# A change to a kernel

A Trainium2 kernel in Tile for eight cores. Each change is traced through the code before it is run; then its result is given, and at the end why.

## The inputs

From the reference program:

~~~python
kernel_name = 'mk_perceiver_d1_seqx_r2_4997ce'
~~~

The reference program's inputs, by name, type and shape, before any split over the cores:

~~~text
x: bfloat16 [1, 256, 512]
ctx_1024: bfloat16 [1, 25088, 512]
L0_xattn_Wq: bfloat16 [128, 512]
L0_xattn_bq: bfloat16 [128]
L0_xattn_Wk: bfloat16 [128, 512]
L0_xattn_bk: bfloat16 [128]
L0_xattn_Wv: bfloat16 [512, 512]
L0_xattn_bv: bfloat16 [512]
L0_attn_W_kv_down: bfloat16 [512, 128]
L0_attn_W_k_up: bfloat16 [128, 512]
L0_attn_W_v_up: bfloat16 [128, 512]
L0_attn_W_q: bfloat16 [512, 512]
L0_attn_W_q_rope: bfloat16 [512, 32]
L0_attn_W_k_rope: bfloat16 [128, 32]
L0_attn_W_o: bfloat16 [512, 512]
L0_ffn_gate_w: bfloat16 [8, 512]
L0_ffn_wg: bfloat16 [8, 512, 128]
L0_ffn_wu: bfloat16 [8, 512, 128]
L0_ffn_wd: bfloat16 [8, 128, 512]
~~~

## The kernel

This version passes the check below.

~~~python
import contextlib
import numpy as np
import ml_dtypes
import concourse.bass as bass
import concourse.tile as tile
from concourse import mybir
F32 = mybir.dt.float32
BF = mybir.dt.bfloat16
U32 = mybir.dt.uint32
ALU = mybir.AluOpType
ACT = mybir.ActivationFunctionType
AX = mybir.AxisListType
N_CORES = 8
S_LOC = 3136
NT = 25
BATCHES = [(0, 3), (3, 6), (6, 11), (11, 16), (16, 21), (21, 25)]
GROUPS = [list(range(8))]
EPS = 1e-5
def input_shard_spec():
    return {"ctx_1024": (None, ("core_a", "core_b", "hbm"), None)}
def _bf(a):
    return np.ascontiguousarray(a).astype(ml_dtypes.bfloat16)
def _tables():
    ident = np.eye(128, dtype=np.float32)
    sel = np.zeros((128, 16), np.float32)
    sel[np.arange(128), np.arange(128) % 16] = 1.0
    half = np.zeros((128, 1), np.float32)
    half[:64] = 1.0
    common = np.concatenate([ident, sel, np.ones((128, 1), np.float32), half], axis=1)
    inv = 1.0 / 10000.0 ** (np.arange(0, 32, 2, dtype=np.float64) / 32)
    fr = np.outer(np.arange(256), inv)
    cos, sin = np.cos(fr), np.sin(fr)
    cs = np.ones((8, 128, 3, 32), np.float32)
    mask = np.zeros((8, 32, 256), np.float32)
    for r in range(8):
        t = slice(32 * r, 32 * r + 32)
        c, s = np.tile(cos[t].T, (2, 1)), np.tile(sin[t].T, (2, 1))
        cs[r, :, 1] = np.concatenate([c, s, c, s])
        cs[r, :, 2] = np.concatenate([c, c, s, s])
        mask[r] = np.where(np.arange(256)[None, :] > 32 * r + np.arange(32)[:, None], -1e30, 0.0)
    rep = np.tile(np.eye(32, dtype=np.float32), (1, 4))
    blkd = np.stack([np.kron(np.eye(4), np.ones((32, 32))), np.tile(np.eye(32), (4, 4))], axis=1)
    return _bf(blkd.reshape(128, 256)), _bf(common), cs.reshape(8, 128, 96), _bf(mask), _bf(rep)
def kernel(tc, ins, outs):
    nc = tc.nc
    blkd_np, common_np, cs_np, mask_np, rep_np = _tables()
    blkd_d = nc.inline_tensor(blkd_np, name="k_blkd")
    common_d = nc.inline_tensor(common_np, name="k_common")
    cs_d = nc.inline_tensor(cs_np, name="k_cs")
    mask_d = nc.inline_tensor(mask_np, name="k_mask")
    rep_d = nc.inline_tensor(rep_np, name="k_rep")
    iota_d = nc.inline_tensor(np.tile(np.arange(8, dtype=np.uint32), (32, 1)), name="k_iota")
    pid = nc.gpsimd.partition_id()
    x_in = ins["x"][0]
    ctx_in = ins["ctx_1024"][0]
    with (
        tc.tile_pool(name="w", bufs=1) as wp,
        tc.tile_pool(name="ct", bufs=3) as ctp,
        tc.tile_pool(name="kt", bufs=6) as ktp,
        tc.tile_pool(name="zt", bufs=4) as ztp,
        tc.tile_pool(name="ps", bufs=1, space=bass.MemoryType.PSUM) as ps,
        contextlib.ExitStack() as late,
        tc.manual_schedule(engines={nc.tensor.engine, nc.vector.engine, nc.scalar.engine}),
    ):
        kstack = contextlib.ExitStack()
        psk = kstack.enter_context(tc.tile_pool(name="psk", bufs=1, space=bass.MemoryType.PSUM))
        xs = wp.tile([128, 2, 512], BF, name="xs")
        wk = wp.tile([128, 512], BF, name="wk")
        wq = wp.tile([128, 512], BF, name="wq")
        common = wp.tile([128, 146], BF, name="common")
        bqk = wp.tile([128, 2], BF, name="bqk")
        ctx = wp.tile([128, NT, 512], BF, name="ctx")
        ident = common[:, 0:128]
        sel = common[:, 128:144]
        ones1 = common[:, 144:145]
        ones64 = common[:, 145:146]
        def act_set(name):
            tc.keep_in_program_order(nc.scalar.preload_act_table_set(name))
        xv = x_in.rearrange("(s j i) d -> j s i d", s=8, j=2, i=16)
        ctx_v = ctx_in[0:3072, :].rearrange("(p t) d -> p t d", t=24)
        nc.sync.dma_start(out=xs[:, 0, :], in_=xv[0])
        nc.scalar.dma_start(out=xs[:, 1, :], in_=xv[1])
        nc.sync.dma_start(out=wk[:], in_=ins["L0_xattn_Wk"][:, :])
        nc.scalar.dma_start(out=common[:], in_=common_d[:, :])
        nc.sync.dma_start(out=ctx[:, 0:3, :], in_=ctx_v[:, 0:3, :])
        nc.scalar.dma_start(out=wq[:], in_=ins["L0_xattn_Wq"][:, :])
        act_set("natural_log_exp_and_others")
        with nc.allow_non_contiguous_dma(reason="bias column"):
            nc.gpsimd.dma_start(out=bqk[:, 0:1], in_=ins["L0_xattn_bq"][:].unsqueeze(1))
            nc.gpsimd.dma_start(out=bqk[:, 1:2], in_=ins["L0_xattn_bk"][:].unsqueeze(1))
        warm = wp.tile([128, 512], BF, name="warm")
        nc.vector.memset(warm[:], 0.0)
        nc.gpsimd.memset(ctx[64:128, 24, :], 0.0)
        for lo, hi in BATCHES[1:]:
            nc.sync.dma_start(out=ctx[:, lo : min(hi, 24), :], in_=ctx_v[:, lo : min(hi, 24), :])
            if hi == 16:
                nc.sync.dma_start(out=ctx[0:64, 24, :], in_=ctx_in[3072:3136, :])
        pwarm = ps.tile([128, 512], F32, tag="u0", name="pwarm")
        for _ in range(7):
            nc.tensor.matmul(pwarm[:], lhsT=warm[:, 0:128], rhs=warm[:], start=True, stop=True)
        epst = wp.tile([128, 2], F32, name="epst")
        nc.gpsimd.memset(epst[:, 0:1], EPS)
        nc.gpsimd.memset(epst[:, 1:2], float(np.log(0.125)))
        st = wp.tile([128, 2, 6], F32, name="st")
        mv = wp.tile([128, 2, 2], F32, name="mv")
        rs = wp.tile([128, 2], F32, name="rs")
        xn = wp.tile([128, 2, 512], BF, name="xn")
        for j in range(2):
            nc.vector.bn_stats(st[:, j, :], xs[:, j, :])
        for j in range(2):
            nc.vector.bn_aggr(mv[:, j, :], st[:, j, :])
        nc.scalar.activation(rs[:], mv[:, :, 1], ACT.Ln, bias=epst[:, 0:1])
        nc.scalar.activation(rs[:], rs[:], ACT.Exp, scale=-0.5)
        for j in range(2):
            nc.vector.tensor_scalar(xn[:, j, :], xs[:, j, :], mv[:, j, 0:1], rs[:, j : j + 1], ALU.subtract, ALU.mult)
        bqkf = wp.tile([128, 2], F32, name="bqkf")
        nc.gpsimd.tensor_copy(bqkf[:], bqk[:])
        wkt = wp.tile([128, 16, 128], BF, name="wkt")
        wkv5 = wk[:].rearrange("e (b i p) -> e b p i", b=8, i=32, p=2)
        for qt in range(4):
            pt = ps.tile([128, 4, 128], BF, tag=("z0", "z1", "u1", "z0")[qt], name="ptk")
            for q in range(4):
                n = qt * 4 + q
                for a in range(4):
                    nc.tensor.transpose(pt[32 * a : 32 * a + 32, q, :], wkv5[:, n // 2, n % 2, :], ident)
            nc.scalar.copy(wkt[:, qt * 4 : qt * 4 + 4, :], pt[:])
        wqt = wp.tile([128, 4, 128], BF, name="wqt")
        xnt = wp.tile([128, 4, 256], BF, name="xnt")
        ptq = ps.tile([128, 4, 128], BF, tag="u0", name="ptq")
        for c in range(4):
            nc.tensor.transpose(ptq[:, c, :], wq[:, c * 128 : (c + 1) * 128], ident)
        ptx = []
        for j in range(2):
            pt = ps.tile([128, 4, 128], BF, tag=("z1", "u1")[j], name="ptx")
            for c in range(4):
                nc.tensor.transpose(pt[:, c, :], xn[:, j, c * 128 : (c + 1) * 128], ident)
            ptx.append(pt)
        act_set("sigmoid_and_others")
        kpt = [None] * 6
        ctxt = [None] * 6
        def tr_batch(g):
            lo, hi = BATCHES[g]
            w = hi - lo
            t = ctp.tile([128, 5, 256], F32, tag="ctxt", name="ctxt")
            ctxt[g] = t
            nc.vector.transpose(
                t[:, 0:w, :].rearrange("p t d -> p (t d)"), ctx[:, lo:hi, :].rearrange("p t d -> p (t d)").bitcast(F32)
            )
        def kp_batch(g):
            w = BATCHES[g][1] - BATCHES[g][0]
            pk = psk.tile([128, 4, 512], F32, tag="kp", name="pk")
            v = ctxt[g][:, 0:w, :].rearrange("p t d -> p (t d)").bitcast(BF).rearrange("p (t b j q) -> p t b j q", t=w, b=8, j=32, q=2)
            for b in range(8):
                for par in range(2):
                    for a in range(4):
                        nc.tensor.matmul(
                            pk[:, a, 0 : w * 32],
                            lhsT=wkt[32 * a : 32 * a + 32, b * 2 + par, :],
                            rhs=v[32 * a : 32 * a + 32, :, b, :, par],
                            start=(b == 0 and par == 0),
                            stop=(b == 7 and par == 1),
                        )
            kt = ktp.tile([128, 5, 4, 32], BF, tag="kpt", name="kpt")
            kpt[g] = kt
            nc.scalar.activation(
                kt[:, 0:w].rearrange("e t a j -> e a t j"),
                pk[:, :, 0 : w * 32].rearrange("e a (t j) -> e a t j", t=w),
                ACT.Identity,
                bias=bqkf[:, 1:2],
            )
        batch_of = {t: g for g, (lo, hi) in enumerate(BATCHES) for t in range(lo, hi)}
        pairs = [(t, min(2, NT - t)) for t in range(0, NT, 2)]
        zsum = wp.tile([128, 512], F32, name="zsum")
        nc.gpsimd.memset(zsum[:], 0.0)
        scale = 1.0 / np.sqrt(128.0)
        LAST = len(pairs) - 2
        def z_pair(n):
            t0, w = pairs[n]
            pz = ps.tile([128, 2, 256], F32, tag=f"z{n % 2}", name="pz")
            for q in range(w):
                g = batch_of[t0 + q]
                nc.tensor.matmul(
                    pz[:, q, :], lhsT=kpt[g][:, t0 + q - BATCHES[g][0], :, :].rearrange("e a j -> e (a j)"), rhs=qpt[:], start=True, stop=True
                )
            zt = ztp.tile([128, 2, 256], BF, tag="z", name="zt")
            nc.scalar.activation(zt[:, 0:w, :], pz[:, 0:w, :], ACT.Sigmoid, scale=scale)
            if n < LAST:
                nc.gpsimd.tensor_tensor(zsum[:], zsum[:], zt[:].rearrange("p a q -> p (a q)"), ALU.add)
            return zt
        pu = [None, None]
        def u_mm(t, zt, m):
            nc.tensor.matmul(pu[m][:], lhsT=zt[:, t % 2, m * 128 : (m + 1) * 128], rhs=ctx[:, t, :], start=(t == 0), stop=(t == NT - 1))
        def u_pair(n, zt):
            for q in range(pairs[n][1]):
                for m in range(2):
                    u_mm(pairs[n][0] + q, zt, m)
        def load(name, src, shape, eng):
            t = wp.tile(shape, BF, name=name)
            eng.dma_start(out=t[:], in_=src)
            return t
        xo = wp.tile([128, 512], BF, name="xo")
        nc.gpsimd.memset(xo[:], 0.0)
        nc.gpsimd.dma_start(out=xo[0:32, :], in_=x_in[bass.ds(pid * 32, 32), :])
        wv = load("wv", ins["L0_xattn_Wv"].rearrange("(c p) d -> p c d", p=128), [128, 4, 512], nc.sync)
        bvb = load("bvb", ins["L0_xattn_bv"][:].unsqueeze(0).to_broadcast([128, 512]), [128, 512], nc.sync)
        wkvd = wp.tile([128, 4, 128], BF, name="wkvd")
        nc.sync.dma_start(out=wkvd[:], in_=ins["L0_attn_W_kv_down"].rearrange("(p c) d -> p c d", p=128))
        wqr = load("wqr", ins["L0_attn_W_q_rope"].rearrange("(p c) d -> p c d", p=128), [128, 4, 32], nc.sync)
        wkr = load("wkr", ins["L0_attn_W_k_rope"][:, :], [128, 32], nc.sync)
        wku = load("wku", ins["L0_attn_W_k_up"][:, :], [128, 512], nc.sync)
        gw = load("gw", ins["L0_ffn_gate_w"][:, :], [8, 512], nc.sync)
        wo = load("wo", ins["L0_attn_W_o"].rearrange("(c p) d -> p c d", p=128), [128, 4, 512], nc.sync)
        wqq = load("wqq", ins["L0_attn_W_q"].rearrange("(p c) d -> p c d", p=128), [128, 4, 512], nc.sync)
        wvu = load("wvu", ins["L0_attn_W_v_up"][:, :], [128, 512], nc.sync)
        wg = load("wg", ins["L0_ffn_wg"].rearrange("e (p c) d -> p e c d", p=128), [128, 8, 4, 128], nc.sync)
        wu = load("wu", ins["L0_ffn_wu"].rearrange("e (p c) d -> p e c d", p=128), [128, 8, 4, 128], nc.sync)
        wd = load("wd", ins["L0_ffn_wd"].rearrange("e p h -> p e h"), [128, 8, 512], nc.sync)
        cs = wp.tile([128, 3, 32], F32, name="cs")
        nc.gpsimd.dma_start(out=cs[:], in_=cs_d[bass.ds(pid, 1), :, :].rearrange("o p (k r) -> (o p) k r", k=3))
        iota = wp.tile([32, 8], U32, name="iota")
        nc.gpsimd.dma_start(out=iota[:], in_=iota_d[:, :])
        onesm = wp.tile([128, 128], BF, name="onesm")
        nc.gpsimd.memset(onesm[:], 1.0)
        meanm = wp.tile([128, 128], BF, name="meanm")
        nc.gpsimd.memset(meanm[:], 1.0 / 512.0)
        qrt = wp.tile([128, 4, 32], BF, name="qrt")
        blkd = wp.tile([128, 2, 128], BF, name="blkd")
        nc.gpsimd.dma_start(out=blkd[:].rearrange("p k n -> p (k n)"), in_=blkd_d[:, :])
        oh = wp.tile([128, 8], BF, name="oh")
        nc.gpsimd.memset(oh[:], 0.0)
        dg3 = wp.tile([128, 32], BF, name="dg3")
        rept = wp.tile([32, 128], BF, name="rept")
        nc.gpsimd.dma_start(out=rept[:], in_=rep_d[:, :])
        mask = wp.tile([32, 256], BF, name="mask")
        nc.gpsimd.dma_start(out=mask[:], in_=mask_d[bass.ds(pid, 1), :, :].rearrange("o p k -> (o p) k"))
        wrot = wp.tile([128, 4, 2, 4, 32], BF, name="wrot")
        nc.gpsimd.tensor_copy(wrot[:, :, 1, 0:2, :], wqr[:].unsqueeze(2).to_broadcast([128, 4, 2, 32]))
        nc.gpsimd.tensor_scalar(
            wrot[:, :, 1, 2:4, 0:16], wqr[:, :, 16:32].unsqueeze(2).to_broadcast([128, 4, 2, 16]), -1.0, None, ALU.mult
        )
        nc.gpsimd.tensor_copy(wrot[:, :, 1, 2:4, 16:32], wqr[:, :, 0:16].unsqueeze(2).to_broadcast([128, 4, 2, 16]))
        kT = wp.tile([128, 2, 8, 32], BF, name="kT")
        kvn = wp.tile([128, 2, 128], BF, name="kvn")
        msg1 = wp.tile([128, 2, 514], BF, name="msg1")
        nc.gpsimd.memset(msg1[:, :, 513:514], 0.0)
        wvt = wp.tile([128, 4, 512], BF, name="wvt")
        wvbar = wp.tile([128, 4], F32, name="wvbar")
        wvneg = wp.tile([128, 4], F32, name="wvneg")
        bvbar = wp.tile([128, 1], F32, name="bvbar")
        bvc = wp.tile([128, 512], BF, name="bvc")
        wobar = wp.tile([128, 4], F32, name="wobar")
        woc = wp.tile([128, 4, 512], BF, name="woc")
        junk = wp.tile([128, 512], BF, name="junk")
        wkut = wp.tile([128, 4, 128], BF, name="wkut")
        wkvdt = wp.tile([128, 4, 128], BF, name="wkvdt")
        gwt = wp.tile([128, 4, 8], BF, name="gwt")
        xotb = wp.tile([128, 4, 32], BF, name="xotb")
        xoc = wp.tile([128, 4, 32], F32, name="xoc")
        nbank = [0]
        def bank(i, shape=(128, 512), dt=F32):
            return psb.tile(list(shape), dt, tag=f"a{i}", name=f"a{i}")
        def bankb(i):
            return bank(i, (128, 1024), BF)
        def prep_x():
            p = bankb(0)
            for c in range(4):
                nc.tensor.transpose(p[:, c * 32 : c * 32 + 32], xo[0:32, c::4], ident[0:32, 0:32])
            nc.vector.tensor_copy(xotb[:], p[:, 0:128].rearrange("p (c r) -> p c r", c=4))
        def prep_x2():
            p = bank(1, (128, 32))
            for c in range(4):
                nc.tensor.matmul(p[:], lhsT=meanm[:], rhs=xotb[:, c, :], start=(c == 0), stop=(c == 3))
            nc.vector.tensor_tensor(xoc[:], xotb[:], p[:].unsqueeze(1).to_broadcast([128, 4, 32]), ALU.subtract)
        def prep_bv():
            nc.scalar.activation(junk[:], bvb[:], ACT.Copy, scale=1.0 / 512.0, accum_out=bvbar[:])
            nc.vector.tensor_scalar(bvc[:], bvb[:], bvbar[:], None, ALU.subtract)
        def prep_wvbar():
            p = bank(2)
            for c in range(4):
                for oc in range(4):
                    nc.tensor.matmul(p[:, c : c + 1], lhsT=wv[:, oc, c * 128 : (c + 1) * 128], rhs=meanm[:, 0:1], start=(oc == 0), stop=(oc == 3))
            nc.vector.tensor_copy(wvbar[:], p[:, 0:4])
            nc.gpsimd.tensor_scalar(wvneg[:], wvbar[:], -1.0, None, ALU.mult)
        wvn = wp.tile([128, 4, 512], BF, name="wvn")
        def prep_wv(c):
            p = bankb(c) if c < 2 else ps.tile([128, 1024], BF, tag=f"u{c - 2}", name="pwv")
            for oc in range(4):
                nc.tensor.transpose(p[:, oc * 128 : (oc + 1) * 128], wv[:, oc, c * 128 : (c + 1) * 128], ident)
            if c < 2:
                nc.vector.tensor_scalar(wvt[:, c, :], p[:, 0:512], wvbar[:, c : c + 1], None, ALU.subtract)
                nc.vector.tensor_copy(wvn[:, c, :], p[:, 0:512])
            else:
                nc.scalar.activation(wvt[:, c, :], p[:, 0:512], ACT.Identity, bias=wvneg[:, c : c + 1])
            return p
        def prep_wo(c):
            nc.scalar.activation(junk[:], wo[:, c, :], ACT.Copy, scale=1.0 / 512.0, accum_out=wobar[:, c : c + 1])
            nc.vector.tensor_scalar(woc[:, c, :], wo[:, c, :], wobar[:, c : c + 1], None, ALU.subtract)
        def prep_kvd():
            p = bankb(3)
            for c in range(4):
                nc.tensor.transpose(p[:, c * 128 : (c + 1) * 128], wkvd[:, c, :], ident)
            nc.vector.tensor_copy(wkvdt[:], p[:, 0:512].rearrange("p (c d) -> p c d", c=4))
        def prep_kr():
            p = bank(2)
            for c in range(4):
                nc.tensor.matmul(p[:, c * 32 : c * 32 + 32], lhsT=wkvdt[:, c, :], rhs=wkr[:], start=True, stop=True)
            v = p[:, 0:128].rearrange("p (c r) -> p c r", c=4)
            nc.vector.tensor_copy(wrot[:, :, 0, 0, :], v)
            nc.vector.tensor_scalar(wrot[:, :, 0, 1, 0:16], v[:, :, 16:32], -1.0, None, ALU.mult)
            nc.vector.tensor_copy(wrot[:, :, 0, 1, 16:32], v[:, :, 0:16])
            nc.vector.tensor_copy(wrot[:, :, 0, 2:4, :], wrot[:, :, 0, 0:2, :])
        def prep_ku():
            p = ps.tile([128, 512], BF, tag="z0", name="pku")
            for g in range(4):
                nc.tensor.transpose(p[:, g * 128 : (g + 1) * 128], wku[:, g * 128 : (g + 1) * 128], ident)
            return p
        def prep_gw():
            p = ps.tile([128, 64], BF, tag="z0", name="pgw")
            for c in range(4):
                nc.tensor.transpose(p[:, c * 8 : c * 8 + 8], gw[:, c::4], ident[0:8, 0:8])
            nc.vector.tensor_copy(gwt[:], p[:, 0:32].rearrange("p (c e) -> p c e", c=4))
        prep = {
            8: [prep_bv, prep_wvbar, lambda: prep_wo(0)],
            9: [lambda: prep_wv(0), lambda: prep_wo(1)],
            10: [lambda: prep_wv(1), lambda: prep_wo(2), lambda: prep_wo(3)],
            11: [],
        }
        tr_batch(0)
        nc.vector.tensor_copy(wqt[:], ptq[:])
        for j in range(2):
            nc.vector.tensor_copy(xnt[:, :, j * 128 : (j + 1) * 128], ptx[j][:])
        kp_batch(0)
        qpt = wp.tile([128, 256], BF, name="qpt")
        pq = ps.tile([128, 256], F32, tag="z1", name="pq")
        for c in range(4):
            nc.tensor.matmul(pq[:], lhsT=wqt[:, c, :], rhs=xnt[:, c, :], start=(c == 0), stop=(c == 3))
        tr_batch(1)
        nc.vector.tensor_scalar(qpt[:], pq[:], bqkf[:, 0:1], None, ALU.add)
        tr_batch(2)
        zts = {}
        for m in range(2):
            pu[m] = ps.tile([128, 512], F32, tag=f"u{m}", name=f"pu{m}")
        def step(n):
            zts[n] = z_pair(n)
            if n > 0:
                u_pair(n - 1, zts[n - 1])
        zts[0] = z_pair(0)
        kp_batch(1)
        u_pair(0, zts[0])
        zts[1] = z_pair(1)
        kp_batch(2)
        tr_batch(3)
        step(2)
        step(3)
        kp_batch(3)
        tr_batch(4)
        step(4)
        step(5)
        kp_batch(4)
        tr_batch(5)
        step(6)
        step(7)
        kp_batch(5)
        kstack.close()
        psb = late.enter_context(tc.tile_pool(name="psb", bufs=1, space=bass.MemoryType.PSUM))
        for n in range(8, LAST):
            step(n)
            for f in prep.get(n, []):
                f()
        zb = wp.tile([128, 512], BF, name="zb")
        zts[LAST] = z_pair(LAST)
        zts[LAST + 1] = z_pair(LAST + 1)
        u_pair(LAST - 1, zts[LAST - 1])
        for f in prep[LAST]:
            f()
        nc.vector.tensor_copy(zb[:], zsum[:])
        for m in range(2):
            for n in range(LAST, len(pairs)):
                for q in range(pairs[n][1]):
                    u_mm(pairs[n][0] + q, zts[n], m)
        rcv1 = wp.tile([128, 2, 514], BF, name="rcv1")
        pr = bank(2, (128, 2))
        for m in range(2):
            col = slice(m * 128, m * 128 + 128)
            nc.tensor.matmul(pr[:, m : m + 1], lhsT=zb[:, m * 128 : m * 128 + 128], rhs=ones1, start=True, stop=False)
            nc.tensor.matmul(pr[:, m : m + 1], lhsT=zb[:, 256 + m * 128 : 384 + m * 128], rhs=ones1, start=False, stop=False)
            for q in range(2):
                nc.tensor.matmul(pr[:, m : m + 1], lhsT=zts[LAST][:, q, col], rhs=ones1, start=False, stop=False)
            nc.tensor.matmul(pr[:, m : m + 1], lhsT=zts[LAST + 1][:, 0, col], rhs=ones64, start=False, stop=True)
        nc.vector.tensor_copy(msg1[:, 0, 0:512], pu[0][:])
        nc.vector.tensor_copy(msg1[:, :, 512:513], pr[:].unsqueeze(2))
        nc.scalar.copy(msg1[:, 1, 0:512], pu[1][:])
        with tc.collective(replica_groups=GROUPS, shared_outs=[rcv1[:]], sems=1) as cc:
            (s1,) = cc.sems
            inc = cc.remote_dma_broadcast_einops(rcv1[:], msg1[:], remote_sem=s1, rearrange="R (S i) j f -> S (R i) j f")
            cc.wait_inc(s1, inc, acquire=[rcv1[:]])
        prep_kvd()
        p2 = prep_wv(2)
        prep_x()
        p3 = prep_wv(3)
        prep_kr()
        prep_x2()
        act_set("natural_log_exp_and_others")
        nc.scalar.copy(wvn[:, 2, :], p2[:, 0:512])
        nc.scalar.copy(wvn[:, 3, :], p3[:, 0:512])
        put = ps.tile([128, 4, 2, 16], F32, tag="z0", name="put")
        for c in range(4):
            for j in range(2):
                nc.tensor.matmul(put[:, c, j, :], lhsT=rcv1[:, j, c * 128 : (c + 1) * 128], rhs=sel, start=True, stop=True)
        psc = [bank(g, (128, 256)) for g in range(4)]
        for g in range(4):
            nc.tensor.matmul(psc[g][:], lhsT=rept[:], rhs=mask[:], start=True, stop=False)
        ut = wp.tile([128, 4, 32], BF, name="ut")
        nc.vector.tensor_copy(ut[:], put[:].rearrange("p c j i -> p c (j i)"))
        rsel = wp.tile([128, 2, 16], BF, name="rsel")
        nc.vector.tensor_tensor(
            rsel[:], sel.unsqueeze(1).to_broadcast([128, 2, 16]), rcv1[:, :, 512:513].to_broadcast([128, 2, 16]), ALU.mult
        )
        rself = rsel[:].rearrange("p j i -> p (j i)")
        pxa = ps.tile([128, 4, 32], F32, tag="z1", name="pxa")
        for oc in range(4):
            for c in range(4):
                nc.tensor.matmul(pxa[:, oc, :], lhsT=wvt[:, c, oc::4], rhs=ut[:, c, :], start=(c == 0), stop=False)
            nc.tensor.matmul(pxa[:, oc, :], lhsT=bvc[:, oc::4], rhs=rself, start=False, stop=True)
        pku = prep_ku()
        x1b = wp.tile([128, 4, 32], BF, name="x1b")
        nc.vector.tensor_tensor(x1b[:], pxa[:], xoc[:], ALU.add)
        sq1 = wp.tile([128, 4, 32], BF, name="sq1")
        nc.scalar.activation(sq1[:], x1b[:], ACT.Square)
        x1c = wp.tile([128, 4, 32], F32, name="x1c")
        nc.vector.tensor_tensor(x1c[:], pxa[:], xoc[:], ALU.add)
        nc.vector.tensor_copy(wkut[:], pku[:].rearrange("p (c d) -> p c d", c=4))
        pk3 = ps.tile([128, 3, 32], F32, tag="u0", name="pk3")
        pvar = ps.tile([128, 32], F32, tag="u1", name="pvar")
        for c in range(4):
            nc.tensor.matmul(pk3[:, 0, :], lhsT=wkvd[:, c, :], rhs=x1b[:, c, :], start=(c == 0), stop=(c == 3))
        for c in range(4):
            nc.tensor.matmul(pvar[:], lhsT=meanm[:], rhs=sq1[:, c, :], start=(c == 0), stop=(c == 3))
        for k in range(2):
            for c in range(4):
                nc.tensor.matmul(
                    pk3[:, 1 + k, :], lhsT=wrot[:, c, k, :, :].rearrange("p a d -> p (a d)"), rhs=x1b[:, c, :], start=(c == 0), stop=(c == 3)
                )
        pf = [None]
        def pf_mm(lhsT, rhs, start=False, stop=False):
            for q in range(4):
                nc.tensor.matmul(pf[0][32 * q : 32 * q + 32, :], lhsT=lhsT, rhs=rhs[:, 128 * q : 128 * q + 128], start=start, stop=stop)
        pqt = ps.tile([128, 4, 32], F32, tag="z0", name="pqt")
        for g in range(4):
            for c in range(4):
                nc.tensor.matmul(pqt[:, g, :], lhsT=wqq[:, c, g * 128 : (g + 1) * 128], rhs=x1b[:, c, :], start=(c == 0), stop=(c == 3))
        rbl = wp.tile([128, 32], F32, name="rbl")
        rb = wp.tile([128, 32], F32, name="rb")
        rbs = wp.tile([128, 32], F32, name="rbs")
        tk = wp.tile([128, 3, 32], F32, name="tk")
        msg2 = wp.tile([128, 2, 32], BF, name="msg2")
        nc.scalar.activation(rbl[:], pvar[:], ACT.Ln, bias=epst[:, 0:1])
        nc.scalar.activation(rb[:], rbl[:], ACT.Exp, scale=-0.5)
        nc.scalar.activation(rbs[:], rbl[:], ACT.Exp, scale=-0.5, bias=epst[:, 1:2])
        nc.vector.tensor_tensor(tk[:], pk3[:], cs[:], ALU.mult)
        nc.vector.tensor_tensor(msg2[:], tk[:, 0:2, :], rb[:].unsqueeze(1).to_broadcast([128, 2, 32]), ALU.mult)
        with tc.collective(replica_groups=GROUPS, shared_outs=[kT[:]], sems=1) as cc:
            (s2,) = cc.sems
            inc = cc.remote_dma_broadcast_einops(
                kT[:], msg2[:].rearrange("p a c -> p (a c)"), remote_sem=s2, repeat="R p (a c) -> S p a R c", sizes={"a": 2}
            )
            cc.wait_inc(s2, inc, acquire=[kT[:]])
        pdm = ps.tile([128, 256], F32, tag="z1", name="pdm")
        for _ in range(5):
            nc.tensor.matmul(pdm[:], lhsT=warm[:, 0:128], rhs=warm[:, 0:256], start=True, stop=True)
        qb = wp.tile([128, 4, 32], BF, name="qb")
        nc.vector.tensor_tensor(qb[:], pqt[:], rbs[:].unsqueeze(1).to_broadcast([128, 4, 32]), ALU.mult)
        nc.vector.tensor_tensor(
            qrt[:], tk[:, 2:3, :].to_broadcast([128, 4, 32]), rbs[:].unsqueeze(1).to_broadcast([128, 4, 32]), ALU.mult
        )
        pqp = [ps.tile([128, 4, 32], F32, tag=("z1", "u0", "u1", "z0")[a], name="pqp") for a in range(4)]
        for g in range(4):
            for a in range(4):
                nc.tensor.matmul(pqp[a][:, g, :], lhsT=wkut[32 * a : 32 * a + 32, g, :], rhs=qb[32 * a : 32 * a + 32, g, :], start=True, stop=True)
        qpr = wp.tile([128, 4, 4, 32], BF, name="qpr")
        for a in range(4):
            (nc.vector.tensor_copy if a % 2 else nc.scalar.copy)(qpr[:, :, a, :], pqp[a][:])
        pf[0] = ps.tile([128, 128], F32, tag="z1", name="pf")
        pf_mm(ident[:, 0:32], xo, start=True)
        pf_mm(rself, bvb)
        prep_gw()
        kTk = [kT[:, k, :, :].rearrange("p s c -> p (s c)") for k in range(2)]
        pkn = ps.tile([128, 2, 128], BF, tag="z0", name="pkn")
        for g in range(4):
            nc.tensor.matmul(psc[g][:], lhsT=qrt[:].rearrange("p a r -> p (a r)"), rhs=kTk[1], start=False, stop=False)
            nc.tensor.matmul(psc[g][:], lhsT=qpr[:, g, :, :].rearrange("p a r -> p (a r)"), rhs=kTk[0], start=False, stop=True)
            if g == 1:
                for h in range(2):
                    nc.tensor.transpose(pkn[:, h, :], kTk[0][:, 128 * h : 128 * h + 128], ident)
        nmx = wp.tile([128, 4], F32, name="nmx")
        sm = wp.tile([128, 4], F32, name="sm")
        rcp = wp.tile([128, 4], F32, name="rcp")
        dgn = wp.tile([128, 4, 32], BF, name="dgn")
        nrm = wp.tile([128, 4, 32], F32, name="nrm")
        pw = wp.tile([128, 4, 256], BF, name="pw")
        pwt = wp.tile([128, 4, 2, 128], BF, name="pwt")
        ot = wp.tile([128, 4, 128], BF, name="ot")
        patt = ps.tile([128, 4, 32], F32, tag="u1", name="patt")
        ptw = [None] * 4
        pot = [None] * 4
        def s_max(g):
            nc.vector.tensor_reduce(nmx[:, g : g + 1], psc[g][:], axis=AX.X, op=ALU.max, negate=True)
        def s_exp(g):
            nc.scalar.activation(pw[:, g, :], psc[g][:], ACT.Exp, bias=nmx[:, g : g + 1], accum_out=sm[:, g : g + 1])
        TR = {0: "u0", 2: "a0", 3: "a1"}
        PV = ("z0", "a2", "a3", "u0")
        def ptile(tag, shape, dt, name):
            return (psb if tag[0] == "a" else ps).tile(shape, dt, tag=tag, name=name)
        def s_tr(g):
            if g != 1:
                ptw[g] = ptile(TR[g], [128, 4 if g == 0 else 2, 128], BF, "ptw")
            else:
                ptw[1] = ptw[0]
            for h in range(2):
                nc.tensor.transpose(ptw[g][:, (2 if g == 1 else 0) + h, :], pw[:, g, h * 128 : (h + 1) * 128], ident)
        def s_cp(lo, hi, eng):
            eng(pwt[:, lo:hi, :, :].rearrange("p g h n -> p (g h) n"), ptw[lo][:])
        def s_pv(g):
            pot[g] = ptile(PV[g], [128, 128], F32, "pot")
            for h in range(2):
                nc.tensor.matmul(pot[g][:], lhsT=kvn[:, h, :], rhs=pwt[:, g, h, :], start=(h == 0), stop=(h == 1))
        def s_out(g, eng):
            eng(ot[:, g, :], pot[g][:])
        def s_att(g):
            for a in range(4):
                nc.tensor.matmul(
                    patt[32 * a : 32 * a + 32, g, :],
                    lhsT=wvu[:, g * 128 + 32 * a : g * 128 + 32 * a + 32],
                    rhs=ot[:, g, 32 * a : 32 * a + 32],
                    start=True,
                    stop=True,
                )
        V, S = nc.vector.tensor_copy, nc.scalar.copy
        for g in range(4):
            s_max(g)
            s_exp(g)
        V(kvn[:], pkn[:])
        s_tr(0)
        s_tr(1)
        s_cp(0, 2, V)
        s_tr(2)
        s_cp(2, 3, V)
        s_pv(0)
        s_pv(1)
        s_tr(3)
        s_cp(3, 4, V)
        nc.vector.reciprocal(rcp[:], sm[:])
        nc.vector.tensor_tensor(
            dgn[:], blkd[:, 1, 0:32].unsqueeze(1).to_broadcast([128, 4, 32]), rcp[:].unsqueeze(2).to_broadcast([128, 4, 32]), ALU.mult
        )
        s_out(0, S)
        s_out(1, S)
        s_pv(2)
        s_pv(3)
        pnrm = bank(0, (128, 4, 32))
        nc.tensor.matmul(pnrm[:].rearrange("p g r -> p (g r)"), lhsT=blkd[:, 0, :], rhs=dgn[:].rearrange("p g r -> p (g r)"), start=True, stop=True)
        s_out(2, S)
        s_out(3, V)
        S(nrm[:], pnrm[:])
        for g in range(4):
            s_att(g)
        for c in range(4):
            pf_mm(ut[:, c, :], wvn[:, c, :])
        att = wp.tile([128, 4, 32], BF, name="att")
        nc.vector.tensor_tensor(att[:], patt[:], nrm[:], ALU.mult)
        py = ps.tile([128, 4, 32], F32, tag="z0", name="py")
        for oc in range(4):
            for c in range(4):
                nc.tensor.matmul(py[:, oc, :], lhsT=woc[:, c, oc::4], rhs=att[:, c, :], start=(c == 0), stop=(c == 3))
        h2 = wp.tile([128, 4, 32], BF, name="h2")
        nc.vector.tensor_tensor(h2[:], py[:], x1c[:], ALU.add)
        for c in range(4):
            pf_mm(att[:, c, :], wo[:, c, :])
        sq2 = wp.tile([128, 4, 32], BF, name="sq2")
        nc.scalar.activation(sq2[:], h2[:], ACT.Square)
        plg = ps.tile([32, 8], F32, tag="u1", name="plg")
        for c in range(4):
            nc.tensor.matmul(plg[:], lhsT=h2[:, c, :], rhs=gwt[:, c, :], start=(c == 0), stop=(c == 3))
        pgu = [[bank(2 * k + m, (128, 4, 32)) for m in range(2)] for k in range(2)]
        def gu(k, m):
            w = (wg, wu)[m]
            for e in range(4):
                for c in range(4):
                    nc.tensor.matmul(pgu[k][m][:, e, :], lhsT=w[:, 4 * k + e, c, :], rhs=h2[:, c, :], start=(c == 0), stop=(c == 3))
        pv2 = ps.tile([128, 32], F32, tag="u0", name="pv2")
        for c in range(4):
            nc.tensor.matmul(pv2[:], lhsT=meanm[:], rhs=sq2[:, c, :], start=(c == 0), stop=(c == 3))
        gu(0, 0)
        gu(1, 0)
        r3l = wp.tile([128, 32], F32, name="r3l")
        r3 = wp.tile([128, 32], F32, name="r3")
        nc.scalar.activation(r3l[:], pv2[:], ACT.Ln, bias=epst[:, 0:1])
        nc.scalar.activation(r3[:], r3l[:], ACT.Exp, scale=-1.5)
        mx8 = wp.tile([32, 8], F32, name="mx8")
        ix8 = wp.tile([32, 8], U32, name="ix8")
        nc.vector.max(mx8[:], plg[:])
        nc.vector.max_index(ix8[:], mx8[:], plg[:])
        nc.vector.tensor_tensor(oh[0:32], iota[:], ix8[:, 0:1].to_broadcast([32, 8]), ALU.is_equal)
        nc.vector.tensor_tensor(dg3[:], ident[:, 0:32], r3[:], ALU.mult)
        pm = ps.tile([128, 8, 32], F32, tag="z0", name="pm")
        for e in range(8):
            nc.tensor.matmul(pm[:, e, :], lhsT=oh[:, e : e + 1].to_broadcast([128, 128]), rhs=dg3[:], start=True, stop=True)
        gu(0, 1)
        gu(1, 1)
        rg = wp.tile([128, 8, 32], F32, name="rg")
        t1 = wp.tile([128, 8, 32], F32, name="t1")
        t2 = wp.tile([128, 8, 32], F32, name="t2")
        it = wp.tile([128, 8, 32], BF, name="it")
        for k in range(2):
            es = slice(4 * k, 4 * k + 4)
            nc.scalar.activation(rg[:, es], pgu[k][0][:], ACT.Relu)
            nc.scalar.activation(t1[:, es], rg[:, es], ACT.Square)
            nc.vector.tensor_tensor(t2[:, es], t1[:, es], pm[:, es], ALU.mult)
        for k in range(2):
            es = slice(4 * k, 4 * k + 4)
            nc.vector.tensor_tensor(it[:, es], t2[:, es], pgu[k][1][:], ALU.mult)
            for e in range(4 * k, 4 * k + 4):
                pf_mm(it[:, e, :], wd[:, e, :], stop=(e == 7))
        msg3 = wp.tile([128, 128], BF, name="msg3")
        nc.vector.tensor_copy(msg3[:], pf[0][:])
        fin = [wp.tile([32, 8, 256], BF, name=f"fin{k}") for k in range(2)]
        with tc.collective(replica_groups=GROUPS, shared_outs=[fin[0][:], fin[1][:]], sems=2) as cc:
            incs = [
                cc.remote_dma_broadcast_einops(
                    fin[k][:], msg3[64 * k : 64 * k + 64, :], remote_sem=cc.sems[k], repeat="R (q r) c -> S r R (q c)", sizes={"q": 2, "r": 32}
                )
                for k in range(2)
            ]
            for k in range(2):
                cc.wait_inc(cc.sems[k], incs[k], acquire=[fin[k][:]])
        for k in range(2):
            eng = (nc.sync, nc.scalar)[k]
            eng.dma_start(out=outs[0][0].rearrange("(s r) d -> r s d", r=32)[:, :, 256 * k : 256 * k + 256], in_=fin[k][:])
~~~

## The check

Each version is built for the chip and then run in the instruction-level simulator with its race detector on. The run must end, and the outputs must be finite and agree with the reference within bounds. A version can fail by a data race, a semaphore race, a deadlock, NaN or inf, wrong values, a read of memory that it has not written, or a refusal by the build. The simulator fills memory that was never written with NaN and refuses most reads of bytes that still belong to an earlier tile. Tile gives a tile its slot at its first write; tiles of one tag take their slots in the order in which the code first writes them, while other ready work may be reordered; a deadlock over slots is found when the kernel is built.

## Change 1, to the kernel above

~~~diff
--- before.py
+++ after.py
@@ -13,7 +13,7 @@
 N_CORES = 8
 S_LOC = 3136
 NT = 25
-BATCHES = [(0, 3), (3, 6), (6, 11), (11, 16), (16, 21), (21, 25)]
+BATCHES = [(0, 2), (2, 5), (5, 10), (10, 15), (15, 20), (20, 25)]
 GROUPS = [list(range(8))]
 EPS = 1e-5
 def input_shard_spec():
@@ -62,8 +62,8 @@
         contextlib.ExitStack() as late,
         tc.manual_schedule(engines={nc.tensor.engine, nc.vector.engine, nc.scalar.engine}),
     ):
-        kstack = contextlib.ExitStack()
-        psk = kstack.enter_context(tc.tile_pool(name="psk", bufs=1, space=bass.MemoryType.PSUM))
+        tstack = contextlib.ExitStack()
+        pst = tstack.enter_context(tc.tile_pool(name="pst", bufs=1, space=bass.MemoryType.PSUM))
         xs = wp.tile([128, 2, 512], BF, name="xs")
         wk = wp.tile([128, 512], BF, name="wk")
         wq = wp.tile([128, 512], BF, name="wq")
@@ -78,64 +78,72 @@
             tc.keep_in_program_order(nc.scalar.preload_act_table_set(name))
         xv = x_in.rearrange("(s j i) d -> j s i d", s=8, j=2, i=16)
         ctx_v = ctx_in[0:3072, :].rearrange("(p t) d -> p t d", t=24)
+        act_set("natural_log_exp_and_others")
         nc.sync.dma_start(out=xs[:, 0, :], in_=xv[0])
         nc.scalar.dma_start(out=xs[:, 1, :], in_=xv[1])
         nc.sync.dma_start(out=wk[:], in_=ins["L0_xattn_Wk"][:, :])
         nc.scalar.dma_start(out=common[:], in_=common_d[:, :])
-        nc.sync.dma_start(out=ctx[:, 0:3, :], in_=ctx_v[:, 0:3, :])
+        nc.sync.dma_start(out=ctx[:, 0:2, :], in_=ctx_v[:, 0:2, :])
         nc.scalar.dma_start(out=wq[:], in_=ins["L0_xattn_Wq"][:, :])
-        act_set("natural_log_exp_and_others")
         with nc.allow_non_contiguous_dma(reason="bias column"):
             nc.gpsimd.dma_start(out=bqk[:, 0:1], in_=ins["L0_xattn_bq"][:].unsqueeze(1))
             nc.gpsimd.dma_start(out=bqk[:, 1:2], in_=ins["L0_xattn_bk"][:].unsqueeze(1))
         warm = wp.tile([128, 512], BF, name="warm")
         nc.vector.memset(warm[:], 0.0)
+        epst = wp.tile([128, 2], F32, name="epst")
+        nc.vector.memset(epst[:, 0:1], EPS)
+        nc.vector.memset(epst[:, 1:2], float(np.log(0.125)))
         nc.gpsimd.memset(ctx[64:128, 24, :], 0.0)
         for lo, hi in BATCHES[1:]:
             nc.sync.dma_start(out=ctx[:, lo : min(hi, 24), :], in_=ctx_v[:, lo : min(hi, 24), :])
-            if hi == 16:
+            if hi == 15:
                 nc.sync.dma_start(out=ctx[0:64, 24, :], in_=ctx_in[3072:3136, :])
         pwarm = ps.tile([128, 512], F32, tag="u0", name="pwarm")
         for _ in range(7):
             nc.tensor.matmul(pwarm[:], lhsT=warm[:, 0:128], rhs=warm[:], start=True, stop=True)
-        epst = wp.tile([128, 2], F32, name="epst")
-        nc.gpsimd.memset(epst[:, 0:1], EPS)
-        nc.gpsimd.memset(epst[:, 1:2], float(np.log(0.125)))
         st = wp.tile([128, 2, 6], F32, name="st")
         mv = wp.tile([128, 2, 2], F32, name="mv")
+        rsl = wp.tile([128, 2], F32, name="rsl")
         rs = wp.tile([128, 2], F32, name="rs")
         xn = wp.tile([128, 2, 512], BF, name="xn")
+        def ln_apply(j):
+            nc.vector.tensor_scalar(xn[:, j, :], xs[:, j, :], mv[:, j, 0:1], rs[:, j : j + 1], ALU.subtract, ALU.mult)
         for j in range(2):
             nc.vector.bn_stats(st[:, j, :], xs[:, j, :])
-        for j in range(2):
             nc.vector.bn_aggr(mv[:, j, :], st[:, j, :])
-        nc.scalar.activation(rs[:], mv[:, :, 1], ACT.Ln, bias=epst[:, 0:1])
-        nc.scalar.activation(rs[:], rs[:], ACT.Exp, scale=-0.5)
-        for j in range(2):
-            nc.vector.tensor_scalar(xn[:, j, :], xs[:, j, :], mv[:, j, 0:1], rs[:, j : j + 1], ALU.subtract, ALU.mult)
+            nc.scalar.activation(rsl[:, j : j + 1], mv[:, j, 1:2], ACT.Ln, bias=epst[:, 0:1])
+            nc.scalar.activation(rs[:, j : j + 1], rsl[:, j : j + 1], ACT.Exp, scale=-0.5)
+        ln_apply(0)
         bqkf = wp.tile([128, 2], F32, name="bqkf")
         nc.gpsimd.tensor_copy(bqkf[:], bqk[:])
         wkt = wp.tile([128, 16, 128], BF, name="wkt")
         wkv5 = wk[:].rearrange("e (b i p) -> e b p i", b=8, i=32, p=2)
+        ptk = []
         for qt in range(4):
-            pt = ps.tile([128, 4, 128], BF, tag=("z0", "z1", "u1", "z0")[qt], name="ptk")
+            pt = pst.tile([128, 4, 128], BF, tag=f"t{qt}", name="ptk")
             for q in range(4):
                 n = qt * 4 + q
                 for a in range(4):
                     nc.tensor.transpose(pt[32 * a : 32 * a + 32, q, :], wkv5[:, n // 2, n % 2, :], ident)
-            nc.scalar.copy(wkt[:, qt * 4 : qt * 4 + 4, :], pt[:])
+            ptk.append(pt)
+        def wkt_copy(qt, eng):
+            eng(wkt[:, qt * 4 : qt * 4 + 4, :], ptk[qt][:])
+        wkt_copy(0, nc.vector.tensor_copy)
+        wkt_copy(1, nc.scalar.copy)
+        wkt_copy(2, nc.scalar.copy)
+        act_set("sigmoid_and_others")
+        ln_apply(1)
         wqt = wp.tile([128, 4, 128], BF, name="wqt")
         xnt = wp.tile([128, 4, 256], BF, name="xnt")
-        ptq = ps.tile([128, 4, 128], BF, tag="u0", name="ptq")
-        for c in range(4):
-            nc.tensor.transpose(ptq[:, c, :], wq[:, c * 128 : (c + 1) * 128], ident)
         ptx = []
         for j in range(2):
-            pt = ps.tile([128, 4, 128], BF, tag=("z1", "u1")[j], name="ptx")
+            pt = ps.tile([128, 4, 128], BF, tag=f"z{j}", name="ptx")
             for c in range(4):
                 nc.tensor.transpose(pt[:, c, :], xn[:, j, c * 128 : (c + 1) * 128], ident)
             ptx.append(pt)
-        act_set("sigmoid_and_others")
+        ptq = ps.tile([128, 4, 128], BF, tag="u0", name="ptq")
+        for c in range(4):
+            nc.tensor.transpose(ptq[:, c, :], wq[:, c * 128 : (c + 1) * 128], ident)
         kpt = [None] * 6
         ctxt = [None] * 6
         def tr_batch(g):
@@ -241,8 +249,9 @@
         nc.gpsimd.tensor_copy(wrot[:, :, 1, 2:4, 16:32], wqr[:, :, 0:16].unsqueeze(2).to_broadcast([128, 4, 2, 16]))
         kT = wp.tile([128, 2, 8, 32], BF, name="kT")
         kvn = wp.tile([128, 2, 128], BF, name="kvn")
-        msg1 = wp.tile([128, 2, 514], BF, name="msg1")
-        nc.gpsimd.memset(msg1[:, :, 513:514], 0.0)
+        msg1 = [wp.tile([128, 514], BF, name=f"msg1{m}") for m in range(2)]
+        for m in range(2):
+            nc.gpsimd.memset(msg1[m][:, 513:514], 0.0)
         wvt = wp.tile([128, 4, 512], BF, name="wvt")
         wvbar = wp.tile([128, 4], F32, name="wvbar")
         wvneg = wp.tile([128, 4], F32, name="wvneg")
@@ -288,10 +297,8 @@
                 nc.tensor.transpose(p[:, oc * 128 : (oc + 1) * 128], wv[:, oc, c * 128 : (c + 1) * 128], ident)
             if c < 2:
                 nc.vector.tensor_scalar(wvt[:, c, :], p[:, 0:512], wvbar[:, c : c + 1], None, ALU.subtract)
-                nc.vector.tensor_copy(wvn[:, c, :], p[:, 0:512])
             else:
                 nc.scalar.activation(wvt[:, c, :], p[:, 0:512], ACT.Identity, bias=wvneg[:, c : c + 1])
-            return p
         def prep_wo(c):
             nc.scalar.activation(junk[:], wo[:, c, :], ACT.Copy, scale=1.0 / 512.0, accum_out=wobar[:, c : c + 1])
             nc.vector.tensor_scalar(woc[:, c, :], wo[:, c, :], wobar[:, c : c + 1], None, ALU.subtract)
@@ -315,10 +322,10 @@
                 nc.tensor.transpose(p[:, g * 128 : (g + 1) * 128], wku[:, g * 128 : (g + 1) * 128], ident)
             return p
         def prep_gw():
-            p = ps.tile([128, 64], BF, tag="z0", name="pgw")
+            p = ps.tile([128, 64], BF, tag="u0", name="pgw")
             for c in range(4):
                 nc.tensor.transpose(p[:, c * 8 : c * 8 + 8], gw[:, c::4], ident[0:8, 0:8])
-            nc.vector.tensor_copy(gwt[:], p[:, 0:32].rearrange("p (c e) -> p c e", c=4))
+            return p
         prep = {
             8: [prep_bv, prep_wvbar, lambda: prep_wo(0)],
             9: [lambda: prep_wv(0), lambda: prep_wo(1)],
@@ -326,16 +333,20 @@
             11: [],
         }
         tr_batch(0)
-        nc.vector.tensor_copy(wqt[:], ptq[:])
+        wkt_copy(3, nc.vector.tensor_copy)
+        tstack.close()
+        kstack = contextlib.ExitStack()
+        psk = kstack.enter_context(tc.tile_pool(name="psk", bufs=1, space=bass.MemoryType.PSUM))
         for j in range(2):
             nc.vector.tensor_copy(xnt[:, :, j * 128 : (j + 1) * 128], ptx[j][:])
+        nc.gpsimd.tensor_copy(wqt[:], ptq[:])
         kp_batch(0)
         qpt = wp.tile([128, 256], BF, name="qpt")
-        pq = ps.tile([128, 256], F32, tag="z1", name="pq")
+        pq = ps.tile([128, 256], F32, tag="u1", name="pq")
         for c in range(4):
             nc.tensor.matmul(pq[:], lhsT=wqt[:, c, :], rhs=xnt[:, c, :], start=(c == 0), stop=(c == 3))
         tr_batch(1)
-        nc.vector.tensor_scalar(qpt[:], pq[:], bqkf[:, 0:1], None, ALU.add)
+        nc.scalar.activation(qpt[:], pq[:], ACT.Identity, bias=bqkf[:, 0:1])
         tr_batch(2)
         zts = {}
         for m in range(2):
@@ -344,8 +355,8 @@
             zts[n] = z_pair(n)
             if n > 0:
                 u_pair(n - 1, zts[n - 1])
+        kp_batch(1)
         zts[0] = z_pair(0)
-        kp_batch(1)
         u_pair(0, zts[0])
         zts[1] = z_pair(1)
         kp_batch(2)
@@ -374,54 +385,60 @@
         for f in prep[LAST]:
             f()
         nc.vector.tensor_copy(zb[:], zsum[:])
-        for m in range(2):
-            for n in range(LAST, len(pairs)):
-                for q in range(pairs[n][1]):
-                    u_mm(pairs[n][0] + q, zts[n], m)
-        rcv1 = wp.tile([128, 2, 514], BF, name="rcv1")
+        rcv1 = [wp.tile([128, 514], BF, name=f"rcv1{m}") for m in range(2)]
         pr = bank(2, (128, 2))
-        for m in range(2):
+        def row_sum(m):
             col = slice(m * 128, m * 128 + 128)
             nc.tensor.matmul(pr[:, m : m + 1], lhsT=zb[:, m * 128 : m * 128 + 128], rhs=ones1, start=True, stop=False)
             nc.tensor.matmul(pr[:, m : m + 1], lhsT=zb[:, 256 + m * 128 : 384 + m * 128], rhs=ones1, start=False, stop=False)
             for q in range(2):
                 nc.tensor.matmul(pr[:, m : m + 1], lhsT=zts[LAST][:, q, col], rhs=ones1, start=False, stop=False)
             nc.tensor.matmul(pr[:, m : m + 1], lhsT=zts[LAST + 1][:, 0, col], rhs=ones64, start=False, stop=True)
-        nc.vector.tensor_copy(msg1[:, 0, 0:512], pu[0][:])
-        nc.vector.tensor_copy(msg1[:, :, 512:513], pr[:].unsqueeze(2))
-        nc.scalar.copy(msg1[:, 1, 0:512], pu[1][:])
-        with tc.collective(replica_groups=GROUPS, shared_outs=[rcv1[:]], sems=1) as cc:
-            (s1,) = cc.sems
-            inc = cc.remote_dma_broadcast_einops(rcv1[:], msg1[:], remote_sem=s1, rearrange="R (S i) j f -> S (R i) j f")
-            cc.wait_inc(s1, inc, acquire=[rcv1[:]])
+        for m in range(2):
+            for n in range(LAST, len(pairs)):
+                for q in range(pairs[n][1]):
+                    u_mm(pairs[n][0] + q, zts[n], m)
+            if m == 0:
+                for k in range(2):
+                    row_sum(k)
+        nc.vector.tensor_copy(msg1[0][:, 0:512], pu[0][:])
+        for m in range(2):
+            nc.vector.tensor_copy(msg1[m][:, 512:513], pr[:, m : m + 1])
+        nc.scalar.copy(msg1[1][:, 0:512], pu[1][:])
+        with tc.collective(replica_groups=GROUPS, shared_outs=[rcv1[0][:], rcv1[1][:]], sems=2) as cc:
+            incs = [
+                cc.remote_dma_broadcast_einops(rcv1[m][:], msg1[m][:], remote_sem=cc.sems[m], rearrange="R (S i) f -> S (R i) f")
+                for m in range(2)
+            ]
+            for m in range(2):
+                cc.wait_inc(cc.sems[m], incs[m], acquire=[rcv1[m][:]])
         prep_kvd()
-        p2 = prep_wv(2)
+        prep_wv(2)
         prep_x()
-        p3 = prep_wv(3)
+        prep_wv(3)
         prep_kr()
         prep_x2()
         act_set("natural_log_exp_and_others")
-        nc.scalar.copy(wvn[:, 2, :], p2[:, 0:512])
-        nc.scalar.copy(wvn[:, 3, :], p3[:, 0:512])
+        for c in range(4):
+            nc.gpsimd.tensor_scalar(wvn[:, c, :], wvt[:, c, :], wvbar[:, c : c + 1], None, ALU.add)
         put = ps.tile([128, 4, 2, 16], F32, tag="z0", name="put")
-        for c in range(4):
-            for j in range(2):
-                nc.tensor.matmul(put[:, c, j, :], lhsT=rcv1[:, j, c * 128 : (c + 1) * 128], rhs=sel, start=True, stop=True)
+        for j in range(2):
+            for c in range(4):
+                nc.tensor.matmul(put[:, c, j, :], lhsT=rcv1[j][:, c * 128 : (c + 1) * 128], rhs=sel, start=True, stop=True)
         psc = [bank(g, (128, 256)) for g in range(4)]
         for g in range(4):
             nc.tensor.matmul(psc[g][:], lhsT=rept[:], rhs=mask[:], start=True, stop=False)
         ut = wp.tile([128, 4, 32], BF, name="ut")
+        rsel = wp.tile([128, 2, 16], BF, name="rsel")
+        for j in range(2):
+            nc.vector.tensor_scalar(rsel[:, j, :], sel, rcv1[j][:, 512:513], None, ALU.mult)
         nc.vector.tensor_copy(ut[:], put[:].rearrange("p c j i -> p c (j i)"))
-        rsel = wp.tile([128, 2, 16], BF, name="rsel")
-        nc.vector.tensor_tensor(
-            rsel[:], sel.unsqueeze(1).to_broadcast([128, 2, 16]), rcv1[:, :, 512:513].to_broadcast([128, 2, 16]), ALU.mult
-        )
         rself = rsel[:].rearrange("p j i -> p (j i)")
         pxa = ps.tile([128, 4, 32], F32, tag="z1", name="pxa")
         for oc in range(4):
-            for c in range(4):
-                nc.tensor.matmul(pxa[:, oc, :], lhsT=wvt[:, c, oc::4], rhs=ut[:, c, :], start=(c == 0), stop=False)
-            nc.tensor.matmul(pxa[:, oc, :], lhsT=bvc[:, oc::4], rhs=rself, start=False, stop=True)
+            nc.tensor.matmul(pxa[:, oc, :], lhsT=bvc[:, oc::4], rhs=rself, start=True, stop=False)
+            for c in range(4):
+                nc.tensor.matmul(pxa[:, oc, :], lhsT=wvt[:, c, oc::4], rhs=ut[:, c, :], start=False, stop=(c == 3))
         pku = prep_ku()
         x1b = wp.tile([128, 4, 32], BF, name="x1b")
         nc.vector.tensor_tensor(x1b[:], pxa[:], xoc[:], ALU.add)
@@ -465,6 +482,7 @@
                 kT[:], msg2[:].rearrange("p a c -> p (a c)"), remote_sem=s2, repeat="R p (a c) -> S p a R c", sizes={"a": 2}
             )
             cc.wait_inc(s2, inc, acquire=[kT[:]])
+        pgw = prep_gw()
         pdm = ps.tile([128, 256], F32, tag="z1", name="pdm")
         for _ in range(5):
             nc.tensor.matmul(pdm[:], lhsT=warm[:, 0:128], rhs=warm[:, 0:256], start=True, stop=True)
@@ -473,6 +491,7 @@
         nc.vector.tensor_tensor(
             qrt[:], tk[:, 2:3, :].to_broadcast([128, 4, 32]), rbs[:].unsqueeze(1).to_broadcast([128, 4, 32]), ALU.mult
         )
+        nc.vector.tensor_copy(gwt[:], pgw[:, 0:32].rearrange("p (c e) -> p c e", c=4))
         pqp = [ps.tile([128, 4, 32], F32, tag=("z1", "u0", "u1", "z0")[a], name="pqp") for a in range(4)]
         for g in range(4):
             for a in range(4):
@@ -483,7 +502,6 @@
         pf[0] = ps.tile([128, 128], F32, tag="z1", name="pf")
         pf_mm(ident[:, 0:32], xo, start=True)
         pf_mm(rself, bvb)
-        prep_gw()
         kTk = [kT[:, k, :, :].rearrange("p s c -> p (s c)") for k in range(2)]
         pkn = ps.tile([128, 2, 128], BF, tag="z0", name="pkn")
         for g in range(4):
~~~

### Trace

1. Hunks in diff order.
- `BATCHES` becomes 2, 3, 5, 5, 5, 5 tiles; the constant `hi == 16` becomes `hi == 15`, and the first ctx load is `0:2`.
- The PSUM pool `psk` (tag `kp`) opens later. A pool `pst` with tags `t0`..`t3` stands in its place until `tstack.close()`.
- The `natural_log_exp` preload moves up; `epst` is memset on VectorE; `rsl` is new; Ln and Exp run per j.
- The `wkt` copies are split over VectorE and ScalarE, `ptx` takes `z0`/`z1`, and `ptq` stays on `u0` but is written after `ptx`.
- `msg1` and `rcv1` become two tiles each, with two collective semaphores.
- `wvn` is rebuilt on GpSimd from `wvt` and `wvbar`; `prep_wv` loses its returned tile.
- `pgw` moves to tag `u0` and earlier; its copy is moved.
- `wqt` is copied by `nc.gpsimd.tensor_copy`; `pq` takes `u1`; `qpt` is made by ScalarE; `kp_batch(1)` precedes `z_pair(0)`.
- `row_sum` is interleaved with the last `u_mm`; `rsel` uses `tensor_scalar`; the `pxa` groups start with `bvc`.

2. Batches. Does each z read a `kpt` already written? `z_pair(0)` needs t 0, 1 (batch 0). `z_pair(1)` needs t 2, 3 (batch 1, tiles 2..4), after `kp_batch(1)`. `step(2)` needs 4 (batch 1) and 5 (batch 2), after `kp_batch(2)`. `step(4)` needs 8, 9 (batch 2); `step(5)` needs 10, 11 (batch 3), after `kp_batch(3)`. `step(7)` needs 14 (batch 3) and 15 (batch 4), after `kp_batch(4)`. `step(8)` needs 16, 17 (batch 4). The last pair needs t 24 in batch 5, local index 4, inside the width of 5. All hold.

3. Loads. Batches 1..5 load 2:5, 5:10, 10:15, 15:20 and 20:24. Tile 24 is loaded at `hi == 15`, which batch (10, 15) meets, and its other 64 partitions come from the memset. Nothing in `ctx` stays unwritten.

4. PSUM space. `ps` holds four one-bank tags. `pst` holds four tiles of 128 × 4 × 128 bf16, 1 KiB per partition, padded to a bank each: 8 banks in all. `pk` is 4 × 512 fp32 = 8 KiB, four banks, opened after `tstack.close()`. The last reader of `pst`, `wkt_copy(3, nc.vector.tensor_copy)`, is written before the close. Eight banks again.

5. Slot order in the head. `u0`: `pwarm`, `ptq`, `pu[0]`. `u1`: `pq`, `pu[1]`. `z0`, `z1`: `ptx`, then `pz`. On VectorE the order is `ln_apply(0)`, `wkt_copy(0)`, `ln_apply(1)`, `tr_batch(0)`, `wkt_copy(3)`, `xnt`. On TensorE it is four `ptk`, two `ptx`, `ptq`. Does this circle? `wkt_copy(0)` needs only `ptk[0]`, which needs `wk` and `common`; `ptx[1]` needs `ln_apply(1)`, which needs `rs` from ScalarE; the four `pst` tags need no release among themselves. No cycle appears.

6. Engines and operands for the moved copies. The new line is `nc.gpsimd.tensor_copy(wqt[:], ptq[:])`. Where does `ptq` live? `ptq = ps.tile([128, 4, 128], BF, tag="u0", name="ptq")`, and `ps` is opened with `space=bass.MemoryType.PSUM`. TensorE transposes write it, so it has to be PSUM. Thus the source operand of a GpSimd instruction is a PSUM tile. The Trainium skill's "PSUM — Partial Sum Buffer" states that GpSimd has neither read nor write ports to PSUM and that a GpSimd op with a PSUM operand fails the compiler's verifier. The engine is named explicitly, so this is not an `nc.any` copy that could be routed elsewhere. The earlier form was `nc.vector.tensor_copy(wqt[:], ptq[:])`, on an engine that does read PSUM. This is an illegal operand at build time, on every schedule.

7. Do other GpSimd lines share it? `wvn[:, c, :]` from `wvt[:, c, :]` with `wvbar[:, c : c + 1]` uses only `wp` tiles, all SBUF. `wvt` is written for c = 0..3 by `prep_wv`, and `wvbar` by `prep_wvbar`, both before it in the code. `bqkf` from `bqk` is SBUF too. Only the `wqt` line is at fault.

8. ScalarE `qpt`: `ACT.Identity` with bias `bqkf[:, 0:1]` reads `pq`, which ScalarE may do. `bqkf` is written earlier by GpSimd. ScalarE meets `kp_batch(0)`'s activation, then `qpt`, then `kp_batch(1)`'s, and no one of them waits on a later one.

9. Collective 1. `msg1[m]` columns 0:512, 512 and 513 are written by copy, copy and memset before the send. `rcv1[m]` has its own semaphore with its own `wait_inc`, so no other increment can meet a wait. The pattern `R (S i) f -> S (R i) f` drops only j. `pr` columns: the m = 0 group has `stop=True` before m = 1 starts, so the second start clears no open group.

10. `rsel` by `tensor_scalar` takes the bf16 pointer scalar `rcv1[j][:, 512:513]`. "VectorE: DVE Perf Modes" lets a [P, 1] operand be read at its own dtype; whether the builder adds a stricter check is not shown. The `pxa` groups: each oc opens with `bvc` `start=True` and closes at c = 3 before the next opens, so the sum is unchanged.

11. `pgw` on `u0`: the previous holder `pk3` is last read by `tk` on VectorE, before in order. The `gwt` copy precedes `pqp[1]` on `u0`, and `qb`, `qrt` ahead of it need nothing from `pqp`. This ordering is free of a cycle.

12. Weighing. Batches, slots, semaphores and sums hold in the traced order. The one certain fault is the GpSimd read of PSUM tile `ptq`, met when the instruction is built or verified, before any simulated step. The forecast is that the build refuses the kernel at `nc.gpsimd.tensor_copy(wqt[:], ptq[:])`.

Verdict before the run: the build refuses it (chance of passing: 3 in 100).

### Result

The version was refused by the build.

~~~text
ValueError: I-340 (InstTensorCopy): ins[0], tensor 'ptq_253', is in PSUM, which the Pool engine (nc.gpsimd) cannot read or write, and the compiler refuses it. Issue this instruction on nc.vector or nc.scalar, or give it a tensor in SBUF
~~~

## Trying a fix

Step 6 found this. The message's ins[0], `ptq_253`, is the `ps` tile `ptq`, and the Pool engine is the `nc.gpsimd` of the `wqt` copy. The copy needs an engine that reads PSUM; VectorE did it before the change and still makes the neighbouring `xnt` copies.

~~~diff
--- before.py
+++ after.py
@@ -340,5 +340,5 @@
         for j in range(2):
             nc.vector.tensor_copy(xnt[:, :, j * 128 : (j + 1) * 128], ptx[j][:])
-        nc.gpsimd.tensor_copy(wqt[:], ptq[:])
+        nc.vector.tensor_copy(wqt[:], ptq[:])
         kp_batch(0)
         qpt = wp.tile([128, 256], BF, name="qpt")
~~~

VectorE may read `ptq`, and no other printed GpSimd line takes a PSUM operand. The copy follows `xnt` in VectorE order and waits only for the `ptq` transposes, which need `wq`, `common` and the release of `u0` by `pwarm`, so no cycle arises. The bank count is unchanged. The remaining risk is a fault hidden by the refusal, mainly the bf16 pointer scalar of `rsel` or the split first collective. Chance of passing: 84 in 100.

The patched version passed the check.

The pass confirms that the engine of this one copy was the fault and that the hidden risks named in the forecast, the bf16 pointer scalar and the split first collective, did not bring a failure in this check. The patch cures the fault for the check, and the patched version was not run on a chip. It gives up the move of the `wqt` copy off VectorE; `nc.scalar.copy` could also read `ptq`, but was not tried.

## Why change 1 failed

The deciding rule is that GpSimd can neither read nor write PSUM, as the Trainium skill's "PSUM — Partial Sum Buffer" states. Before the change the `wqt` copy was protected by its engine: `nc.vector` may read `ptq` there. The builder applies the rule to the named engine and the tile's memory, so neither the copy's place in the order nor its data matters.

On a chip. The build refuses this version, so no program exists and nothing reaches a chip.

The trace in hindsight. Step 6 decided it: it followed `ptq` back to its pool, saw the explicit `nc.gpsimd`, and cited the PSUM rule.

The trace named no second fault, and none showed. Step 10 left open whether the builder would refuse the bf16 pointer scalar `rcv1[j][:, 512:513]`. The patched version keeps that line and passes, so the doubt is closed for this check. The same pass supports the conclusions of steps 2 to 4, 7, 9 and 11, whose lines it keeps, and covers the order that has `kp_batch(1)` before `zts[0]`.

To carry over. When a change puts an instruction of any kind on `nc.gpsimd`, trace each operand to its pool: a tile from a pool opened with `space=bass.MemoryType.PSUM` is refused as source or destination.
